# A change to a kernel

A Trainium2 kernel in Tile for eight cores. Each change is traced through the code before it is run; then its result is given, and at the end why.

## The inputs

From the reference program:

~~~python
kernel_name = 'mk_adaln_d1_jaxref_r4_a8c630'
_drawn_inputs = setup_float32
def setup_float32(seed: int=0):
    np.random.seed(seed)
    _w = jnp.asarray
    def _L0_attn_setup():
        import jax, jax.numpy as jnp
        import numpy as np
        B, S, DIM = (2, 512, 256)
        H, DH = (16, 64)
        WIN = 128
        key = jax.random.key(0)
        k1, k2, k3 = jax.random.split(key, 3)
        x = jax.random.normal(k1, (B, S, DIM), dtype=jnp.float32)
        Wqkv = jax.random.normal(k2, (DIM, 3 * H * DH), dtype=jnp.float32) * DIM ** (-0.5)
        Wout = jax.random.normal(k3, (H * DH, DIM), dtype=jnp.float32) * (H * DH) ** (-0.5)
        return {'x': x, 'Wqkv': Wqkv, 'Wout': Wout}
    _L0_attn_in = _L0_attn_setup()
    def _L0_ffn_setup():
        import math
        import jax, jax.numpy as jnp
        import numpy as np
        B, L, D, FF, E, K = (4, 512, 256, 1024, 8, 2)
        CAPACITY_FACTOR = 1.25
        T = B * L
        CAP = math.ceil(CAPACITY_FACTOR * T * K / E)
        key = jax.random.key(0)
        ks = jax.random.split(key, 7)
        return {'h': jax.random.normal(ks[0], (B, L, D), dtype=jnp.float32), 'gate_w': 0.02 * jax.random.normal(ks[1], (E, D), dtype=jnp.float32), 'gate_b': jnp.zeros((E,), dtype=jnp.float32), 'W1': 0.02 * jax.random.normal(ks[2], (E, D, FF), dtype=jnp.float32), 'b1': jnp.zeros((E, FF), dtype=jnp.float32), 'W2': 0.02 * jax.random.normal(ks[3], (E, FF, D), dtype=jnp.float32), 'b2': jnp.zeros((E, D), dtype=jnp.float32)}
    _L0_ffn_in = _L0_ffn_setup()
    _L0_c = _w((lambda *s: np.random.randn(*s).astype(np.float32) * 0.05)(2, 256))
    _L0_wmod = _w((lambda *s: np.random.randn(*s).astype(np.float32) * 0.05)(256, 6 * 256) * 256 ** (-0.5))
    _d = {'L0_attn_x': _L0_attn_in['x'], 'L0_attn_Wqkv': _L0_attn_in['Wqkv'], 'L0_attn_Wout': _L0_attn_in['Wout'], 'L0_ffn_gate_w': _L0_ffn_in['gate_w'], 'L0_ffn_gate_b': _L0_ffn_in['gate_b'], 'L0_ffn_W1': _L0_ffn_in['W1'], 'L0_ffn_b1': _L0_ffn_in['b1'], 'L0_ffn_W2': _L0_ffn_in['W2'], 'L0_ffn_b2': _L0_ffn_in['b2'], 'L0_c': _L0_c, 'L0_wmod': _L0_wmod}
    _x0 = _d['L0_attn_x']
    _d['L0_attn_x'] = jax.random.normal(jax.random.fold_in(jax.random.key(0), 1), (2, 2048, 256), dtype=_x0.dtype)
    del _x0
    return _d
def setup_float32(seed=0):
    import zlib
    import numpy as np
    out = dict(_drawn_inputs(seed))
    spreads = {'L0_ffn_gate_b': (0.0, 0.8), 'L0_ffn_b1': (0.0, 0.8), 'L0_ffn_b2': (0.0, 0.8)}
    factors = {'L0_ffn_gate_w': 5.811, 'L0_ffn_W1': 7.522, 'L0_ffn_W2': 6.024}
    for name, (base, spread) in spreads.items():
        noise = np.random.default_rng([zlib.crc32(name.encode()), seed]).standard_normal(out[name].shape)
        drawn = base * np.exp(spread * noise) if base else spread * noise
        out[name] = jnp.asarray(drawn.astype(out[name].dtype))
    for name, factor in factors.items():
        out[name] = (out[name] * factor).astype(out[name].dtype)
    return out
def setup_inputs():
    return {k: jnp.asarray(v).astype(jnp.bfloat16) for k, v in setup_float32(0).items()}
~~~

## The kernel

This version passes the check below. Parts that the changes do not touch are left out, as marked.

~~~python
import concourse.bass as bass
import concourse.tile as tile
from concourse import mybir
BF = mybir.dt.bfloat16
HF = mybir.dt.float16
F32 = mybir.dt.float32
U32 = mybir.dt.uint32
I32 = mybir.dt.int32
ACTF = mybir.ActivationFunctionType
ALU = mybir.AluOpType
AX = mybir.AxisListType
ENG = mybir.EngineType
# ... lines 13 to 18 left out
def kernel(tc, ins, outs):
# ... lines 20 to 28 left out
    with tc.sbuf_pool(name="const", bufs=1) as cp, tc.sbuf_pool(name="work", bufs=2) as wp, \
            tc.psum_pool(name="ps", bufs=1) as pp:
        bufs = {"s": 3, "a": 4, "acc": 1}
        def psum(tag, shape, dt, name):
            return pp.tile(shape, dt, name=name, tag=tag, bufs=bufs[tag])
# ... lines 34 to 70 left out
        wps_ = psum("s", [128, 512], F32, "warm")
# ... lines 72 to 79 left out
        nc.gpsimd.affine_select(out=ident[:], in_=ones_f[:], compare_op=ALU.is_equal, fill=0.0, base=0,
                                pattern=[[-1, 128]], channel_multiplier=1)
        ones_b = cp.tile([128, 128], BF, name="ones_b")
        nc.vector.memset(ones_b[:], 1.0)
        tri_b = cp.tile([128, 128], BF, name="tri_b")
        nc.gpsimd.affine_select(out=tri_b[:], in_=ones_b[:], compare_op=ALU.is_ge, fill=0.0, base=0,
# ... lines 86 to 88 left out
        iotaS = cp.tile([128, 512], HF, name="iotaS")
        nc.gpsimd.iota(iotaS[:], pattern=[[1, 512]], base=1, channel_multiplier=0, allow_small_or_imprecise_dtypes=True)
        iota1 = cp.tile([128, 256], HF, name="iota1")
# ... lines 92 to 106 left out
        nc.vector.tensor_scalar(out=fmask[:], in0=flag[:], scalar1=-1.0, scalar2=1e30, op0=ALU.add, op1=ALU.mult)
# ... lines 108 to 113 left out
        ident_h = cp.tile([128, 128], HF, name="ident_h")
        nc.vector.tensor_copy(ident_h[:], ident[:])
        ident_b = cp.tile([128, 128], BF, name="ident_b")
        nc.vector.tensor_copy(ident_b[:], ident[:])
        ce = cp.tile([128, 2], F32, name="ce")
        nc.scalar.activation(out=ce[:], in_=cT[:], func=ACTF.Exp, scale=-1.0)
        nc.vector.tensor_scalar(out=ce[:], in0=ce[:], scalar1=1.0, scalar2=None, op0=ALU.add)
        nc.vector.reciprocal(out=ce[:], in_=ce[:])
        sc = cp.tile([128, 2], F32, name="sc")
        nc.vector.tensor_tensor(out=sc[:], in0=cT[:], in1=ce[:], op=ALU.mult)
        scB = cp.tile([128, 2, 128], BF, name="scB")
        nc.vector.tensor_copy(scB[:], sc[:].unsqueeze(2).to_broadcast([128, 2, 128]))
        modT = cp.tile([128, 6, 2], F32, name="modT")
        def mod_cols(m0, m1):
            modp = psum(side[0], [128, 512], F32, "modp")
# ... lines 129 to 135 left out
        sa, sb = modT[:, 0, :], modT[:, 3, :]
        ca1 = cp.tile([128, 2], F32, name="ca1")
        cb1 = cp.tile([128, 2], F32, name="cb1")
        side = ["a"]
        def mod_rows(gp, j, gi):
            for k in range(2):
                nc.tensor.matmul(gp[:, j * 256:(j + 1) * 256], lhsT=scB[:, k, :], rhs=wmod_sb[:, k, gi * 256:(gi + 1) * 256],
                                 start=(k == 0), stop=(k == 1))
        def gate(g, m):
            shape = list(m.shape)
            sg = wp.tile(shape, F32, name="sg%d" % shape[1], bufs=1)
            nc.vector.tensor_scalar(out=sg[:], in0=m, scalar1=0.0, scalar2=2.0, op0=ALU.is_ge, op1=ALU.mult)
            yield
            mag = wp.tile(shape, F32, name="mag%d" % shape[1], bufs=1)
            nc.vector.scalar_tensor_tensor(out=mag[:], in0=sg[:], scalar=-1.0, in1=m, op0=ALU.add, op1=ALU.mult)
# ... lines 151 to 153 left out
            nc.vector.scalar_tensor_tensor(out=g, in0=sg[:], scalar=-1.0, in1=mag[:], op0=ALU.add, op1=ALU.mult)
# ... lines 155 to 157 left out
        h_n = cp.tile([128, 5, 256], HF, name="h_n")
        hT = cp.tile([128, 2, 640], HF, name="hT")
# ... lines 160 to 164 left out
        def ln1(blocks, between=lambda: None):
            n = len(blocks)
            lo, hi = min(blocks), max(blocks) + 1
            rs1 = wp.tile([128, n], F32, name="rs1%d" % lo)
# ... lines 169 to 174 left out
            nmr = wp.tile([128, 1], F32, name="nmr")
            last = blocks[-1]
            nc.vector.scalar_tensor_tensor(out=nmr[:], in0=mv1[:, last, 0:1], scalar=-1.0, in1=rs1[:, last - lo:last - lo + 1],
                                           op0=ALU.mult, op1=ALU.mult)
            for i in blocks[:-1]:
                nc.vector.tensor_scalar(out=h_n[:, i, :], in0=x_sb[:, i, :], scalar1=mv1[:, i, 0:1], scalar2=rs1[:, i - lo:i - lo + 1],
                                        op0=ALU.subtract, op1=ALU.mult)
# ... lines 182 to 185 left out
            for k in range(2):
                yield "psum"
                tp = psum(side[0], [128, 512], HF, "tp")
# ... lines 189 to 194 left out
                else:
                    nc.vector.tensor_scalar(out=dst, in0=src, scalar1=ca1[:, k:k + 1], scalar2=sa[:, k:k + 1],
                                            op0=ALU.mult, op1=ALU.add)
                yield
        def first_mod():
            for _ in mod_cols(0, 4):
                pass
            nc.vector.tensor_scalar(out=ca1[:], in0=modT[:, 1, :], scalar1=1.0, scalar2=None, op0=ALU.add)
            warm(5)
            stats1((3, 4))
        def emit(g, n=1000):
            for _ in range(n):
                if next(g, "end") == "end":
                    return
# ... lines 209 to 215 stand in the diff
                                op0=ALU.mult)
        def v_half(j, hf):
            yield "psum"
            ps = psum(side[0], [128, 512], F32, "vps")
            for k in range(2):
                nc.tensor.matmul(ps[:], lhsT=hT[:, k, j * 128:(j + 1) * 128],
                                 rhs=wqkv_sb[:, k, 2048 + hf * 512:2048 + (hf + 1) * 512], start=(k == 0), stop=(k == 1))
            yield
            dst = v_sb[:, j, hf * 8:hf * 8 + 8, 0:64]
            src = ps[:].rearrange("p (h d) -> p h d", d=64)
            if j == 0 and hf == 0:
                nc.vector.tensor_scalar(out=dst, in0=src, scalar1=flag[:, 0:1], scalar2=None, op0=ALU.mult)
# ... lines 228 to 234 left out
        def qk_pair(hf, p):
            q0 = 256 * hf
            ps = psum("a", [128, 512], F32, "qps")
            for k in range(2):
                nc.tensor.matmul(ps[:, 0:256], lhsT=wqkv_sb[:, k, p * 128:(p + 1) * 128], rhs=hT[:, k, 128 + q0:384 + q0],
                                 start=(k == 0), stop=(k == 1))
            nc.scalar.copy(out=qT[:, p, q0:q0 + 256], in_=ps[:, 0:256])
            k0, k1 = (0, 384) if hf == 0 else (384, 640)
            ps = psum("a", [128, 512], F32, "kps")
            for k in range(2):
                nc.tensor.matmul(ps[:, 0:k1 - k0], lhsT=wqkv_sb[:, k, 1024 + p * 128:1024 + (p + 1) * 128], rhs=hT[:, k, k0:k1],
                                 start=(k == 0), stop=(k == 1))
            nc.vector.tensor_copy(kT[:, p, k0:k1], ps[:, 0:k1 - k0])
        rec_all = cp.tile([128, 2, 8, 2, 2], F32, name="rec_all")
        def attn_scores(hf, p):
            pss = [psum("s", [128, 512], F32, "sps%d" % h) for h in range(2)]
            for (j, i0, i1, s0) in ((0, 0, 1, 0), (1, 0, 2, 1), (2, 1, 2, 3)):
                for h in range(2):
                    r = slice(h * 64, h * 64 + 64)
                    nc.tensor.matmul(pss[h][:, s0 * 128:(s0 + i1 - i0) * 128],
                                     lhsT=kT[r, p, (2 * hf + j) * 128:(2 * hf + j + 1) * 128],
                                     rhs=qT[r, p, (2 * hf + i0) * 128:(2 * hf + i1) * 128], start=True, stop=True)
            pt = wp.tile([128, 2, 2, 2, 128], HF, name="pt", bufs=4)
            for h in range(2):
                nc.scalar.activation(out=pt[:, h].rearrange("p b c d -> p (b c d)"), in_=pss[h][:], func=ACTF.Exp, scale=0.125)
            for b in range(2):
                sgn = 1 if b == 0 else -1
                nc.gpsimd.affine_select(out=pt[:, :, :, b, :], in_=pt[:, :, :, b, :], compare_op=ALU.is_ge, fill=0.0,
# ... lines 263 to 265 left out
        def attn_av(hf, p, pt):
            ops = psum("a", [128, 2, 2, 65], F32, "ops")
# ... lines 268 to 274 left out
            o = wp.tile([128, 2, 128], HF, name="o", bufs=4)
            nc.vector.tensor_tensor(out=o[:].rearrange("q i (h d) -> q i h d", d=64),
                                    in0=ops[:, :, :, 0:64], in1=rec.to_broadcast([128, 2, 2, 64]), op=ALU.mult)
            return o
        def attn_tr(hf, p, o):
            tp = psum("a", [128, 256], HF, "otp")
            for i in range(2):
                nc.tensor.transpose(tp[:, i * 128:(i + 1) * 128], o[:, i, :], ident_h[:])
            oT = wp.tile([128, 256], HF, name="oT", bufs=4)
# ... lines 284 to 289 left out
        oks = {}
        def sums_in_range(hf):
            rec = rec_all[:, hf].rearrange("p a b c -> p (a b c)")
            cl = wp.tile([128, 32], F32, name="cl", bufs=1)
            nc.vector.tensor_scalar(out=cl[:], in0=rec, scalar1=1.0 / 32768.0, scalar2=64.0, op0=ALU.max, op1=ALU.min)
            yield
            eq = wp.tile([128, 32], F32, name="eq", bufs=1)
            nc.vector.tensor_tensor(out=eq[:], in0=cl[:], in1=rec, op=ALU.is_equal)
            yield "psum"
            ps = psum("a", [1, 32], F32, "okp")
            nc.tensor.matmul(ps[:], lhsT=one_c[:], rhs=eq[:], start=True, stop=True)
            yield
            ok = wp.tile([1, 1], I32, name="ok")
            nc.vector.tensor_reduce(out=ok[:], in_=ps[:], op=ALU.min, axis=AX.X)
            yield
            yield
            oks[hf] = nc.values_load_multi_w_load_instructions(ok[0:1, 0:1], min_val=0, max_val=128,
                                                               skip_runtime_bounds_check_because="a count of 128 rows")[1][0]
            yield
        def attend_safe(hf, acc):
            bank, bank2 = [psum("s", [128, 512], F32, "bank%d" % i) for i in range(2)]
            ss = wp.tile([128, 512], F32, name="ss", tag="ohw", bufs=1)
            ptt = wp.tile([128, 512], HF, name="ptt", tag="ohw2", bufs=1)
            o = wp.tile([128, 2, 128], F32, name="so", tag="yb", bufs=1)
            col = wp.tile([128, 4], F32, name="col", bufs=1)
            mx, rc = col[:, 0:2], col[:, 2:4]
            nc.tensor.matmul(acc[:].rearrange("p a b -> p (a b)"), lhsT=wz[:, 0:128], rhs=wz[:], start=True, stop=True)
            qp = wp.tile([128, 256], HF, name="qp", tag="hm0", bufs=2)
            kp = wp.tile([128, 384], HF, name="kp", tag="hm2", bufs=2)
            vp = wp.tile([128, 3, 130], HF, name="vp", tag="hm4", bufs=2)
            wo = wp.tile([128, 256], HF, name="wo", tag="hm6", bufs=2)
            with tc.For_i(0, 8) as p:
                nc.vector.tensor_copy(qp[:], qT[:, bass.ds(p, 1), hf * 256:hf * 256 + 256].rearrange("r o d -> r (o d)"))
                nc.vector.tensor_copy(kp[:], kT[:, bass.ds(p, 1), hf * 256:hf * 256 + 384].rearrange("r o d -> r (o d)"))
                nc.vector.tensor_copy(vp[:], v_sb[:].rearrange("p b h d -> p b (h d)")[:, 2 * hf:2 * hf + 3, bass.ds(p * 130, 130)])
                nc.vector.tensor_copy(wo[:], woutg[:, bass.ds(p, 1), :].rearrange("p o d -> p (o d)"))
                for i in range(2):
# ... lines 327 to 334 left out
                    if kb == 0:
                        nc.vector.tensor_scalar(out=s3[:, :, 0:128], in0=s3[:, :, 0:128], scalar1=fmask[:, 0:1], scalar2=None, op0=ALU.add)
                    for base, sgn in ((-1, 1), (128, -1)):
                        nc.gpsimd.affine_select(out=s3, in_=s3, compare_op=ALU.is_ge, fill=-1e30, base=base,
                                                pattern=[[0, 2], [sgn, 256]], channel_multiplier=-sgn)
                    nc.vector.tensor_reduce(out=mx, in_=s3, op=ALU.max, axis=AX.X)
                    nc.vector.tensor_scalar(out=mx, in0=mx, scalar1=-0.125, scalar2=None, op0=ALU.mult)
# ... lines 342 to 352 left out
                    nc.vector.tensor_tensor(out=o[:, i, :].rearrange("p (h d) -> p h d", h=2), in0=av[:, :, 0:64],
                                            in1=rc.unsqueeze(2).to_broadcast([128, 2, 64]), op=ALU.mult)
                for i in range(2):
                    nc.tensor.transpose(bank[:, i * 128:(i + 1) * 128], o[:, i, :], ident[:])
                nc.vector.tensor_copy(ptt[:, 0:256], bank[:, 0:256])
                for i in range(2):
                    nc.tensor.matmul(acc[:, i, :], lhsT=ptt[:, i * 128:(i + 1) * 128], rhs=wo[:],
                                     start=False, stop=True, skip_group_check=True)
        gwm = cp.tile([128, 2, 8], F32, name="gwm")
# ... lines 362 to 367 stand in the diff
            yield "psum"
            yield from mod_cols(4, 12)
            nc.vector.tensor_scalar(out=cb1[:], in0=modT[:, 4, :], scalar1=1.0, scalar2=None, op0=ALU.add)
# ... lines 371 to 382 stand in the diff
            gwTf = wp.tile([128, 2, 8], F32, name="gwTf", bufs=1)
            sbB = wp.tile([128, 2, 128], F32, name="sbB", bufs=1)
            nc.vector.tensor_copy(sbB[:], sb.unsqueeze(2).to_broadcast([128, 2, 128]))
            yield "psum"
            ps = psum(side[0], [128, 256], BF, "gwp")
            for k in range(2):
                nc.tensor.transpose(ps[:, k * 8:(k + 1) * 8], gw8[:, k * 128:(k + 1) * 128], ident_b[0:8, 0:8])
            nc.tensor.transpose(ps[:, 128:256], b1n[:], ident_b[:])
            yield
            nc.vector.tensor_copy(gwTf[:].rearrange("p a b -> p (a b)"), ps[:, 0:16])
            yield
            nc.vector.tensor_copy(b1f[:].rearrange("p a b -> p (a b)"), ps[:, 128:192])
            yield
            for k in range(2):
                nc.vector.tensor_scalar(out=gwm[:, k, :], in0=gwTf[:, k, :], scalar1=cb1[:, k:k + 1], scalar2=None, op0=ALU.mult)
            yield "psum"
            ps2 = psum(side[0], [128, 512], F32, "cstp")
# ... lines 400 to 402 left out
            nc.vector.tensor_tensor(out=cstB[:], in0=ps2[:, 0:8], in1=gbias[:], op=ALU.add)
            yield
        x1 = cp.tile([128, 4, 256], F32, name="x1")
        h2n = cp.tile([128, 4, 256], F32, name="h2n")
        h2b = cp.tile([128, 4, 256], BF, name="h2b")
        lg = cp.tile([128, 4, 8], F32, name="lg")
        def post(hf, acc):
            bl = slice(2 * hf, 2 * hf + 2)
            nc.vector.tensor_tensor(out=x1[:, bl, :], in0=acc[:], in1=x_sb[:, 1 + 2 * hf:3 + 2 * hf, :], op=ALU.add)
            yield
            st = wp.tile([128, 2, 6], F32, name="st")
            mv = wp.tile([128, 2, 2], F32, name="mv")
            for i in range(2):
                nc.vector.bn_stats(out=st[:, i, :], in_=x1[:, 2 * hf + i, :])
                yield
            for i in range(2):
                nc.vector.bn_aggr(out=mv[:, i, :], in_=st[:, i, :])
            yield
            rs2 = wp.tile([128, 2], F32, name="rs2")
            nc.scalar.activation(out=rs2[:], in_=mv[:, :, 1], func=ACTF.Ln, bias=eps_t[:, 0:1])
            yield
            nc.scalar.activation(out=rs2[:], in_=rs2[:], func=ACTF.Exp, scale=-0.5)
            yield
            yield
            for i in range(2):
                nc.vector.tensor_scalar(out=h2n[:, 2 * hf + i, :], in0=x1[:, 2 * hf + i, :], scalar1=mv[:, i, 0:1],
                                        scalar2=rs2[:, i:i + 1], op0=ALU.subtract, op1=ALU.mult)
                yield
            yield "psum"
            tq = psum("a", [128, 512], F32, "tq")
            for i in range(2):
                for k in range(2):
                    nc.tensor.transpose(tq[:, (2 * i + k) * 128:(2 * i + k + 1) * 128], h2n[:, 2 * hf + i, k * 128:(k + 1) * 128], ident[:])
            yield
            h2T = wp.tile([128, 512], F32, name="h2T", bufs=1)
# ... lines 438 to 445 stand in the diff
                for k in range(2):
                    nc.tensor.matmul(lp[:, i * 8:i * 8 + 8], lhsT=h2T[:, (2 * i + k) * 128:(2 * i + k + 1) * 128], rhs=gwm[:, k, :],
                                     start=(k == 0), stop=(k == 1))
            yield
            yield
            nc.vector.tensor_tensor(out=lg[:, bl, :], in0=lp[:, 0:16].rearrange("p (i e) -> p i e", i=2),
                                    in1=cstB[:].unsqueeze(1).to_broadcast([128, 2, 8]), op=ALU.add)
            yield
        m8 = cp.tile([128, 4, 8], F32, name="m8")
        ix = cp.tile([128, 4, 8], U32, name="ix")
        oh = cp.tile([128, 4, 3, 8], BF, name="oh")
        slot = cp.tile([128, 4, 2], F32, name="slot")
# ... lines 458 to 460 left out
        def routing(hf):
            bl = slice(2 * hf, 2 * hf + 2)
            for i in range(2 * hf, 2 * hf + 2):
                nc.vector.max(out=m8[:, i, :], in_=lg[:, i, :])
            yield
            for i in range(2 * hf, 2 * hf + 2):
                nc.vector.max_index(out=ix[:, i, :], in_max=m8[:, i, :], in_values=lg[:, i, :])
            yield
            nc.vector.tensor_tensor(out=oh[:, bl, 0:2, :], in0=ix[:, bl, 0:2].unsqueeze(3).to_broadcast([128, 2, 2, 8]),
                                    in1=iota8[:].unsqueeze(1).unsqueeze(1).to_broadcast([128, 2, 2, 8]), op=ALU.is_equal)
            yield
            nc.vector.tensor_tensor(out=oh[:, bl, 2, :], in0=oh[:, bl, 0, :], in1=oh[:, bl, 1, :], op=ALU.add)
            yield "psum"
            ps = psum("a", [128, 512], F32, "cps")
            f = lambda i: oh[:, 2 * hf + i].rearrange("p c e -> p (c e)")
            nc.tensor.matmul(ps[:, 48:72], lhsT=ones_b[:], rhs=f(0), start=True, stop=False)
            nc.tensor.matmul(ps[:, 48:72], lhsT=ones_b[:], rhs=f(1), start=False, stop=True)
            nc.tensor.matmul(ps[:, 0:24], lhsT=tri_b[:], rhs=f(0), start=True, stop=True)
            nc.tensor.matmul(ps[:, 24:48], lhsT=ones_b[:], rhs=f(0), start=True, stop=False)
            nc.tensor.matmul(ps[:, 24:48], lhsT=tri_b[:], rhs=f(1), start=False, stop=True)
            yield
            yield
            cc = cc_[hf]
            nc.vector.tensor_copy(cc[:].rearrange("p i f -> p (i f)"), ps[:, 0:72])
            yield
            n_e = cc[:, 2, 16:24]
            nc.vector.tensor_scalar(out=nb[hf][:, 0, :], in0=n_e, scalar1=1.0, scalar2=None, op0=ALU.max)
            inc = wp.tile([128, 8], F32, name="inc")
            nc.vector.tensor_tensor_scan(out=inc[:], data0=n_e, data1=zero8[:], initial=0.0, op0=ALU.add, op1=ALU.add)
            yield
            nc.vector.tensor_tensor(out=nb[hf][:, 1, :], in0=inc[:], in1=n_e, op=ALU.subtract)
            nc.vector.tensor_tensor(out=inc[:], in0=inc[:], in1=n_e, op=ALU.subtract)
            yield
            sl = wp.tile([128, 2, 8], F32, name="sl")
            nc.vector.tensor_tensor(out=sl[:], in0=cc[:, 0:2, 16:24], in1=inc[:].unsqueeze(1).to_broadcast([128, 2, 8]), op=ALU.add)
            yield
            sl2 = wp.tile([128, 2, 2, 8], F32, name="sl2")
            nc.vector.tensor_tensor(out=sl2[:], in0=sl[:].unsqueeze(2).to_broadcast([128, 2, 2, 8]), in1=oh[:, bl, 0:2, :], op=ALU.mult)
            yield
            nc.vector.tensor_reduce(out=slot[:, bl, :], in_=sl2[:], op=ALU.add, axis=AX.X)
            yield
        def probs():
            ex = wp.tile([128, 4, 8], F32, name="ex", bufs=1)
            nc.vector.tensor_tensor(out=ex[:], in0=m8[:], in1=m8[:, :, 0:1].to_broadcast([128, 4, 8]), op=ALU.subtract)
            yield
            nc.scalar.activation(out=ex[:], in_=ex[:], func=ACTF.Exp)
            yield
            yield
            se = wp.tile([128, 4, 1], F32, name="se", bufs=1)
            nc.vector.tensor_reduce(out=se[:], in_=ex[:], op=ALU.add, axis=AX.X)
            yield
            nc.vector.reciprocal(out=se[:], in_=se[:])
            yield
            nc.vector.tensor_tensor(out=prb[:], in0=ex[:, :, 0:2], in1=se[:].to_broadcast([128, 4, 2]), op=ALU.mult)
            yield
        ybT = [cp.tile([128, 2, 768], BF, name="ybT%d" % h) for h in range(2)]
# ... lines 517 to 522 left out
        consts = {key: nc.values_load_multi_w_load_instructions(one_i[0:1, :], engines=[et], min_val=1, max_val=256,
                                                                skip_runtime_bounds_check_because=why)[1]
                  for key, (_, et) in engs.items()}
        def y_psum(tag):
            y = psum(tag, [128, 2, 256], F32, "y_" + tag)
            nc.tensor.matmul(y[:].rearrange("p a b -> p (a b)"), lhsT=wz[:, 0:128], rhs=wz[:], start=True, stop=True)
            ytiles.append(y)
        chain = []
        waiting = []
        def fill(psum_ok=True):
            if waiting and not psum_ok:
                return
            waiting.clear()
            while chain:
                try:
                    if next(chain[0]):
                        waiting.append(1)
                    return
# ... lines 541 to 548 stand in the diff
                hf = self.hf
                self.posr = wp.tile([128, 2, 8], F32, name="posr")
                nc.vector.tensor_tensor(out=self.posr[:], in0=cc_[hf][:, 0:2, 16:24], in1=oh[:, 2 * hf:2 * hf + 2, 2, :], op=ALU.mult)
                ld = lambda r, et, lo, hi: nc.values_load_multi_w_load_instructions(
                    nb[hf][0:1, r, :], engines=[et], min_val=lo, max_val=hi, skip_runtime_bounds_check_because=why)[1]
                self.ns = {key: ld(0, engs[key][1], 1, 256) for key in ("dve", "pe", "act")}
                self.base = ld(1, ENG.Activation, 0, 512)
            def pick(self, e):
                for key in ("dve", "pe", "act"):
# ... lines 558 to 561 left out
                    self.shp[key, e] = eng.shape_register(r)
                    if key == "act":
                        eng.move_shape([self.shp[key, e]], [[(one, n)]])
                    elif key == "pe":
                        self.shp["pe0", e] = eng.shape_register(r + 1)
                        eng.move_shape([self.shp[key, e], self.shp["pe0", e]], [[(one, n)], [(0, n)]])
                    else:
                        self.shp["dve2", e] = eng.shape_register(r + 1)
                        eng.move_shape([self.shp[key, e], self.shp["dve2", e]], [[(one, n)], [(step, 2), (one, n)]])
                sdve = self.shp["dve", e]
                self.ohe[e] = []
                for i in range(2):
                    o = wp.tile([128, 256], BF, name="ohe%d" % i, bufs=3)
                    nc.vector.tensor_scalar(out=o[:].shape_from_register(sdve), in0=iota1[:].shape_from_register(sdve),
                                            scalar1=self.posr[:, i, e:e + 1], scalar2=None, op0=ALU.is_equal)
                    self.ohe[e].append(o)
            def gather(self, e):
                hf, spe = self.hf, self.shp["pe", e]
                ps = psum("a", [128, 2, 256], F32, "xps")
                ohe = self.ohe.pop(e)
                for k in range(2):
                    for i in range(2):
# ... lines 584 to 593 stand in the diff
                xg = self.xg[e]
                hm = self.hm.setdefault(e, [])
                for f in (f0, f0 + 2):
                    on_act = f == f0
                    o = psum("s" if on_act else "a", [128, 2, 256], F32, "hps")
                    for j in range(2):
                        for k in range(2):
                            nc.tensor.matmul(o[:, j, :].shape_from_register(spe), lhsT=w1_sb[:, e, k, (f + j) * 128:(f + j + 1) * 128],
                                             rhs=xg[:, k, :].shape_from_register(spe), start=(k == 0), stop=(k == 1 and on_act))
                        if not on_act:
                            c0 = e * 8 + f + j
                            nc.tensor.matmul(o[:, j, :].shape_from_register(spe), lhsT=b1n[:],
                                             rhs=ident_b[:, c0:c0 + 1].to_broadcast([128, 256]).shape_from_register(self.shp["pe0", e]),
                                             start=False, stop=True)
                    m = wp.tile([128, 2, 256], BF, name="hm%d" % f, bufs=2)
                    if on_act:
# ... lines 610 to 621 stand in the diff
                for f in range(8):
                    nc.tensor.matmul(ytiles[e % 2][:, k, :].shape_from_register(spe), lhsT=w2_sb[:, e, f, k * 128:(k + 1) * 128],
                                     rhs=hm[f].shape_from_register(spe), start=(f == 0), stop=False)
                nc.tensor.matmul(ytiles[e % 2][:, k, :].shape_from_register(spe), lhsT=b2n[:, k * 128:(k + 1) * 128],
                                 rhs=ident_b[:, e:e + 1].to_broadcast([128, 256]).shape_from_register(self.shp["pe0", e]),
                                 start=False, stop=True)
            def store(self, e):
                nc.scalar.copy(out=ybT[self.hf][:, :, bass.ds(self.base[e], 256)], in_=ytiles[e % 2][:])
            def step(self, e):
# ... lines 631 to 648 left out
        cw = cp.tile([128, 4, 2], F32, name="cw")
        def exchange_counts():
            cnt2 = cp.tile([128, 16], F32, name="cnt2")
            nc.vector.tensor_tensor(out=cnt2[:], in0=cc_[0][:, 2, 0:16], in1=cc_[1][:, 2, 0:16], op=ALU.add)
            with tc.collective(replica_groups=[list(range(8))], shared_outs=[every[:]], sems=1) as cc:
                (recv,) = cc.sems
                inc = cc.remote_dma_broadcast_einops(every[:], cnt2[:], remote_sem=recv, repeat="R p f -> S p R f")
                cc.wait_inc(recv, inc, acquire=[every[:]])
            yield
        def keep_weights():
            base = cp.tile([128, 16], F32, name="base")
            ev2 = cp.tile([128, 16, 8], F32, name="ev2")
            nc.vector.tensor_tensor(out=ev2[:], in0=every[:].rearrange("p r f -> p f r"),
                                    in1=ltm[:].unsqueeze(1).to_broadcast([128, 16, 8]), op=ALU.mult)
            yield
            nc.vector.tensor_reduce(out=base[:], in_=ev2[:], op=ALU.add, axis=AX.X)
            yield
            base1 = cp.tile([128, 16], F32, name="base1")
            nc.vector.tensor_tensor(out=base1[:], in0=base[:], in1=cc_[0][:, 2, 0:16], op=ALU.add)
            pos = cp.tile([128, 4, 16], F32, name="pos")
            for hf, b in ((0, base), (1, base1)):
                nc.vector.tensor_tensor(out=pos[:, 2 * hf:2 * hf + 2, :], in0=cc_[hf][:, 0:2, 0:16],
                                        in1=b[:].unsqueeze(1).to_broadcast([128, 2, 16]), op=ALU.add)
                yield
            nc.vector.scalar_tensor_tensor(out=pos[:], in0=pos[:], scalar=CAP, in1=oh[:, :, 0:2, :].rearrange("p i c e -> p i (c e)"),
                                           op0=ALU.is_le, op1=ALU.mult)
            yield
            nc.vector.tensor_reduce(out=cw[:], in_=pos[:].rearrange("p i (c e) -> p i c e", c=2), op=ALU.add, axis=AX.X)
            yield
# ... lines 678 to 703 stand in the diff
        def combine(hf):
            yb = wp.tile([128, 4, 256], BF, name="yb", bufs=1)
            for j in range(2):
                yt = psum("a", [128, 2, 256], BF, "ytp")
                for s in range(2):
                    for k in range(2):
                        q = 2 * j + s
                        nc.tensor.transpose(yt[:, s, k * 128:(k + 1) * 128], ybT[hf][:, k, q * 128:(q + 1) * 128], ident_b[:])
                yield
                nc.vector.tensor_tensor(out=yb[:, 2 * j:2 * j + 2, :], in0=yt[:], in1=gb_b[:].unsqueeze(1).to_broadcast([128, 2, 256]), op=ALU.mult)
                yield
            yield
            for i in range(2):
                ps = psum("a", [128, 256], F32, "fps")
                for s in range(4):
                    nc.tensor.matmul(ps[:], lhsT=ohT[hf][:, s, i * 128:(i + 1) * 128], rhs=yb[:, s, :], start=(s == 0), stop=(s == 3))
                yield
                yield
                nc.vector.tensor_tensor(out=res[hf][:, i, :], in0=ps[:], in1=x1[:, 2 * hf + i, :], op=ALU.add)
                yield
        of = out[:, :, :].rearrange("b s d -> (b s) d").rearrange("(r i p) d -> p r i d", r=8, p=128)
        def send(hf):
            fin = cp.tile([128, 8, 512], BF, name="fin%d" % hf, tag="wqkv_sb" if hf == 0 else "kq")
# ... lines 727 to 736 left out
        pts, os_, oTs, accs = {}, {}, {}, {}
        N = len(seq)
        def at(t, n):
            def rest(psum_ok=False):
                for _ in range(n):
                    fill(psum_ok or t >= N - 1 or side[0] == "acc")
            if t + 1 < N:
                qk_pair(*seq[t + 1])
                rest(True)
            u = t - 2
            if 0 <= u < N:
                os_[u] = attn_av(*seq[u], pts.pop(u))
                rest()
            if t < N:
                pts[t] = attn_scores(*seq[t])
                rest()
            u = t - 3
            if 0 <= u < N:
                oTs[u] = attn_tr(*seq[u], os_.pop(u))
            u = t - 4
            if 0 <= u < N:
                hf, p = seq[u]
                if p == 0:
# ... lines 760 to 766 stand in the diff
        for t in range(12):
            if t == 4:
                side[0] = "a"
            at(t, 1 if t < 10 else 2)
            if 2 <= t < 10:
# ... lines 772 to 778 stand in the diff
        chain.extend([post(0, accs[0]), routing(0)])
        for t in range(12, 17):
            at(t, 2)
        while chain:
            fill()
        ex0.load()
        at(17, 0)
        g1 = sums_in_range(1)
        emit(g1, 2)
        ex0.pick(0)
        ex0.pick(1)
        ex0.gather(0)
        y_psum("a")
        at(18, 0)
        emit(g1)
        ex0.pick(2)
        ex0.gather(1)
        ex0.mm1(0, 0)
# ... lines 797 to 803 stand in the diff
            ex0.step(e)
        while chain:
            fill()
        ex1.load()
        ex1.pick(0)
        ex0.step(8)
# ... lines 810 to 822 stand in the diff
        order.__exit__(None, None, None)
~~~

## The check

Each version is built for the chip and then run in the instruction-level simulator with its race detector on. The run must end, and the outputs must be finite and agree with the reference within bounds. A version can fail by a data race, a semaphore race, a deadlock, NaN or inf, wrong values, a read of memory that it has not written, or a refusal by the build. The simulator fills memory that was never written with NaN and refuses most reads of bytes that still belong to an earlier tile. Tile gives a tile its slot at its first write; tiles of one tag take their slots in the order in which the code first writes them, while other ready work may be reordered; a deadlock over slots is found when the kernel is built.

## Change 1, to the kernel above

~~~diff
--- before.py
+++ after.py
@@ -209,7 +209,7 @@
         stats1((1, 2, 0))
         emit(ln1((1, 2, 0), first_mod))
         qT = cp.tile([128, 8, 512], HF, name="qT", tag="kq")
-        kT = cp.tile([128, 8, 640], HF, name="kT")
+        kT = cp.tile([128, 8, 640], HF, name="kT", tag="kT")
         v_sb = cp.tile([128, 5, 16, 65], HF, name="v_sb")
         nc.gpsimd.memset(v_sb[:, :, :, 64:65], 1.0)
         nc.gpsimd.tensor_scalar(out=v_sb[:, 0, :, 64:65], in0=v_sb[:, 0, :, 64:65], scalar1=flag[:, 0:1], scalar2=None,
@@ -362,6 +362,8 @@
         cstB = cp.tile([128, 8], F32, name="cstB")
         b1f = cp.tile([128, 8, 8], F32, name="b1f")
         gb_b = cp.tile([128, 256], F32, name="gb_b")
+        cbR = cp.tile([128, 256], F32, name="cbR")
+        sbR = cp.tile([128, 256], F32, name="sbR")
         woutg = cp.tile([128, 8, 256], HF, name="woutg")
         ga_b = cp.tile([128, 256], F32, name="ga_b")
         def prep_ga():
@@ -371,12 +373,18 @@
             yield "psum"
             gp = psum(side[0], [128, 512], F32, "gp")
             mod_rows(gp, 0, 2)
+            mod_rows(gp, 1, 4)
+            yield
+            nc.vector.tensor_scalar(out=cbR[:], in0=gp[:, 256:512], scalar1=1.0, scalar2=None, op0=ALU.add)
             yield
             yield from gate(ga_b[:], gp[:, 0:256])
         def prep_gb():
             yield "psum"
             gp = psum(side[0], [128, 512], F32, "gp")
             mod_rows(gp, 0, 5)
+            mod_rows(gp, 1, 3)
+            yield
+            nc.vector.tensor_copy(sbR[:], gp[:, 256:512])
             yield
             yield from gate(gb_b[:], gp[:, 0:256])
         def prep_gate():
@@ -438,8 +446,10 @@
             nc.scalar.copy(out=h2T[:], in_=tq[:])
             for i in range(2):
                 yield
-                nc.vector.tensor_scalar(out=h2b[:, 2 * hf + i, :], in0=x1[:, 2 * hf + i, :], scalar1=mv[:, i, 0:1],
-                                        scalar2=rs2[:, i:i + 1], op0=ALU.subtract, op1=ALU.mult)
+                hm_ = wp.tile([128, 256], F32, name="hmod", bufs=1)
+                nc.gpsimd.tensor_tensor(out=hm_[:], in0=h2n[:, 2 * hf + i, :], in1=cbR[:], op=ALU.mult)
+                yield
+                nc.gpsimd.tensor_tensor(out=h2b[:, 2 * hf + i, :], in0=hm_[:], in1=sbR[:], op=ALU.add)
             yield "psum"
             lp = psum("a", [128, 512], F32, "lp")
             for i in range(2):
@@ -541,8 +551,8 @@
                 except StopIteration:
                     chain.pop(0)
         class Experts:
-            def __init__(self, hf):
-                self.hf = hf
+            def __init__(self, hf, rate):
+                self.hf, self.rate = hf, rate
                 self.shp = {}
                 self.ohe, self.xg, self.hm = {}, {}, {}
             def load(self):
@@ -584,10 +594,8 @@
                         nc.tensor.matmul(ps[:, k, :].shape_from_register(spe), lhsT=h2b[:, 2 * hf + i, k * 128:(k + 1) * 128],
                                          rhs=ohe[i][:].shape_from_register(spe), start=(i == 0), stop=(i == 1))
                 xg = wp.tile([128, 2, 256], BF, name="xg", bufs=3)
-                s1 = self.shp["dve", e]
-                for k in range(2):
-                    nc.vector.tensor_scalar(out=xg[:, k, :].shape_from_register(s1), in0=ps[:, k, :].shape_from_register(s1),
-                                            scalar1=cb1[:, k:k + 1], scalar2=sb[:, k:k + 1], op0=ALU.mult, op1=ALU.add)
+                s2 = self.shp["dve2", e]
+                nc.vector.tensor_copy(xg[:].shape_from_register(s2), ps[:].shape_from_register(s2))
                 self.xg[e] = xg
             def mm1(self, e, f0):
                 spe, sact, sdve2 = self.shp["pe", e], self.shp["act", e], self.shp["dve2", e]
@@ -610,12 +618,13 @@
                         for j in range(2):
                             nc.scalar.activation(out=m[:, j, :].shape_from_register(sact), in_=o[:, j, :].shape_from_register(sact),
                                                  func=ACTF.Relu, bias=b1f[:, e, f + j:f + j + 1])
+                        for _ in range(self.rate[0]):
                             fill()
                     else:
                         nc.vector.tensor_scalar(out=m[:].shape_from_register(sdve2), in0=o[:].shape_from_register(sdve2),
                                                 scalar1=0.0, scalar2=None, op0=ALU.max)
-                        fill()
-                        fill()
+                        for _ in range(self.rate[1]):
+                            fill()
                     hm += [m[:, 0, :], m[:, 1, :]]
             def mm2(self, e, k):
                 spe, hm = self.shp["pe", e], self.hm[e]
@@ -678,26 +687,36 @@
             nc.vector.tensor_tensor(out=cw[:], in0=cw[:], in1=prb[:], op=ALU.mult)
             yield
         ohT = [cp.tile([128, 4, 256], BF, name="ohT%d" % h) for h in range(2)]
+        late = {}
+        def slots(hf):
+            if hf == 0:
+                late["ohs"] = cp.tile([128, 2, 2, 2, 512], BF, name="ohs", tag="kT")
+            ohs_ = late["ohs"]
+            for i in range(2):
+                for ch in range(2):
+                    nc.gpsimd.tensor_scalar(out=ohs_[:, hf, i, ch, :], in0=iotaS[:], scalar1=slot[:, 2 * hf + i, ch:ch + 1], scalar2=None,
+                                            op0=ALU.is_equal)
+                    yield
+        def diagonals(hf):
+            if hf == 0:
+                late["diag"] = wp.tile([128, 4, 2, 128], BF, name="diag", tag="ohw", bufs=1)
+            diag = late["diag"]
+            for i in range(2):
+                for ch in range(2):
+                    b = 2 * hf + i
+                    nc.vector.tensor_scalar(out=diag[:, b, ch, :], in0=ident_b[:], scalar1=cw[:, b, ch:ch + 1], scalar2=None, op0=ALU.mult)
+                yield
         def weights(hf):
-            ohs = wp.tile([128, 2, 512], BF, name="ohw", bufs=1)
-            oht = wp.tile([128, 2, 512], BF, name="ohw2", bufs=1)
-            for i in range(2):
-                b = 2 * hf + i
-                nc.vector.tensor_scalar(out=ohs[:, i, :], in0=iotaS[:], scalar1=slot[:, b, 0:1], scalar2=cw[:, b, 0:1], op0=ALU.is_equal, op1=ALU.mult)
-                yield
-                nc.vector.tensor_scalar(out=oht[:, i, :], in0=iotaS[:], scalar1=slot[:, b, 1:2], scalar2=cw[:, b, 1:2], op0=ALU.is_equal, op1=ALU.mult)
-                yield
-                nc.vector.tensor_tensor(out=ohs[:, i, :], in0=ohs[:, i, :], in1=oht[:, i, :], op=ALU.add)
-                yield
-            yield
+            ohs_, diag = late["ohs"], late["diag"]
             for j in range(2):
-                wps = psum("a", [128, 2, 256], BF, "wps")
+                wps = psum("a", [128, 2, 256], F32, "wps")
                 for s in range(2):
                     for i in range(2):
-                        q = 2 * j + s
-                        nc.tensor.transpose(wps[:, s, i * 128:(i + 1) * 128], ohs[:, i, q * 128:(q + 1) * 128], ident_b[:])
-                yield
-                yield
+                        for ch in range(2):
+                            q = 2 * j + s
+                            nc.tensor.matmul(wps[:, s, i * 128:(i + 1) * 128], lhsT=ohs_[:, hf, i, ch, q * 128:(q + 1) * 128],
+                                             rhs=diag[:, 2 * hf + i, ch, :], start=(ch == 0), stop=(ch == 1))
+                    yield
                 nc.scalar.copy(out=ohT[hf][:, 2 * j:2 * j + 2, :], in_=wps[:])
                 yield
         res = [cp.tile([128, 2, 256], BF, name="res%d" % h) for h in range(2)]
@@ -760,7 +779,7 @@
                     accs[hf] = psum("acc", [128, 2, 256], F32, "acc")
                 attn_proj(p, oTs.pop(u), accs[hf])
             rest(True)
-        ex0, ex1 = Experts(0), Experts(1)
+        ex0, ex1 = Experts(0, (1, 2)), Experts(1, (1, 1))
         qk_pair(0, 0)
         side[0] = "acc"
         chain.extend([prep_ga(), ln1((3, 4)), v_half(3, 0), v_half(3, 1), v_half(4, 0), v_half(4, 1), prep_gate(), prep_gb()])
@@ -772,7 +791,7 @@
                 nc.gpsimd.tensor_tensor(out=woutg[:, t - 2, :], in0=wout_sb[:, t - 2, :], in1=ga_b[:], op=ALU.mult)
             if t == 9:
                 chain.insert(0, sums_in_range(0))
-        while chain:
+        while 0 not in oks:
             fill()
         with tc.If(oks[0] < 128, preferred_fallthrough_block=True):
             attend_safe(0, accs[0])
@@ -797,7 +816,7 @@
         at(19, 0)
         with tc.If(oks[1] < 128, preferred_fallthrough_block=True):
             attend_safe(1, accs[1])
-        chain.extend([post(1, accs[1]), routing(1), probs(), exchange_counts()])
+        chain.extend([post(1, accs[1]), routing(1), probs(), exchange_counts(), slots(0), slots(1)])
         ex0.mm1(0, 4)
         y_psum("acc")
         for e in range(1, 8):
@@ -810,13 +829,13 @@
         ex1.pick(1)
         ex1.gather(0)
         ex0.store(7)
-        chain.extend([keep_weights(), weights(0), weights(1), combine(0)])
+        chain.extend([keep_weights(), diagonals(0), weights(0), combine(0), diagonals(1), weights(1)])
         for e in range(8):
             ex1.step(e)
             if e == 6:
-                while chain:
-                    fill()
                 send(0)
+        while chain:
+            fill()
         ex1.finish()
         emit(combine(1))
         send(1)
~~~

### Trace

1. The diff, in order.
- `kT` gets `tag="kT"`.
- New constants `cbR` and `sbR`, [128,256] F32.
- `prep_ga` and `prep_gb` each compute a second row group in columns 256:512 of `gp`, evacuate it, and gain one `yield`.
- `post` writes `h2b` by two GpSimd ops through a new tile `hmod`.
- `Experts` takes `rate`.
- `gather` evacuates by one copy with `dve2`.
- `mm1` fills by `rate`.
- `weights` becomes `slots` (tile `ohs`, tag "kT"), `diagonals` (tile `diag`, tag "ohw") and matmuls into an F32 `wps`.
- The drain before the first `If` becomes `while 0 not in oks`.
- The ex0 chain gains `slots(0), slots(1)`.
- The ex1 chain is reordered, and the drain before `send(0)` moves after the loop.

2. Tag "kT". kT takes 8 x 640 x 2 = 10240 bytes; `ohs` takes 2 x 2 x 2 x 512 x 2 = 8192 and fits. Could `ohs` be written while kT is still read? The last readers are `attn_scores` at t=15 and `attend_safe(1, accs[1])`. `slots(0)` enters the chain after that `If`, so its first write follows every kT read in code, and the slot release orders it.

3. Row groups. `mod_rows(gp, 1, 4)` reads wmod columns 1024:1280 and `mod_rows(gp, 1, 3)` reads 768:1024, both inside 1536. The modT chunks 4 and 3 feed `cb1` and `sb`, so the indices agree. Both groups share one 2 KiB bank: each runs start, then stop, before the next begins. By the Trainium skill's PSUM page a first matmul clears bits and not data, so the finished first group survives the second group's start.

4. Is `ga_b` written before `woutg` at t=2? Fills: t=0 gives 3, t=1 gives 3, t=2 gives 4, so 10 come before the `woutg` line, and `side[0] == "acc"` lets all of them run. `prep_ga` spends two on "psum", two in `mod_cols(4, 12)`, one on the rows, one on `cbR`, then `gate`: `sg`, `mag`, final write. Lines 151 to 153 can add one more; 10 still covers it, with none to spare.

5. Modulation moved before the gather. `h2n` is (x1 - mean) * rs in F32. `h2b = h2n*cbR + sbR` equals the old `cb1`/`sb` affine, because each valid one-hot column selects one token. All GpSimd operands are SBUF. `hmod` has one buffer; its second use waits for the first `h2b` add. `cbR` and `sbR` come from `prep_ga` and `prep_gb`, which precede `post(0)` in the FIFO chain. The router still takes `gwm` and `cstB`, which fold the same values.

6. `gather`: the `dve2` shape is (step, 2), (one, n), already used for `m` and `o` of the same [128,2,256] shape. The source is F32 PSUM on VectorE, one PSUM input, and the destination is BF in SBUF. Legal, and PE reads only n columns.

7. `weights`. `ohs[tok, slot]` as lhsT times diag(cw) gives [slot, token], summed over two choices: the old transposed weight. Each group of two matmuls has start at ch=0 and stop at ch=1, in sequence. `wps` is 2 x 256 x 4 = 2048 bytes, one bank. `diag` is 4 x 2 x 128 x 2 = 2048 bytes, the size of `ss` under the same tag. `iotaS` reaches 512, exact in fp16. GpSimd writes `ohs` from SBUF only. `slot` comes from `routing(0)`, in the chain before, and from `routing(1)`, earlier in this chain; `cw` comes from `keep_weights`, earlier in the next one.

8. Does `send(0)` read `res[0]` before `combine(0)` writes it? Nexts needed: `keep_weights` 7 (ev2, base, pos twice, compare, reduce, product); `diagonals(0)` 2, total 9; `weights(0)` 3 per j, total 15; `combine(0)` 2 per j for 4, one more, then 3 per i for 6, total 26. The last `res` write lies in the 26th. The chain is empty beforehand, since `while chain` drains it before `ex1.load()`, and no yield here is "psum". Each `mm1` with rate (1, 1) gives 2 fills. The body of `step` is left out; ex0's opening `mm1(0, 0)` and `mm1(0, 4)` indicate two calls per expert, so 4 fills. Steps 0 to 6 give 28, at least 26. First trip covers nexts 1 to 4, step 3 covers 13 to 16, step 6 covers 25 to 28. `diagonals(1)` and `weights(1)` finish by the end of the drain before `combine(1)`.

9. PSUM "a" pressure: `y_psum("a")` holds one of four slots. `wps` lives across two fills, during which one `hps`, and possibly an `xps`, is taken; each has its own evacuation in code order, so three free slots suffice.

10. First `If`. `oks[0]` is set by `sums_in_range(0)`, inserted at the front at t=9; `while 0 not in oks` guarantees it. Leftovers may be `prep_gate` and `prep_gb`; `attend_safe(0)` uses neither, and both precede `post(0)`.

11. Does the leftover hurt tag "acc", with one buffer? `accs[1]` is first written at t=12, where u=8, and needs `accs[0]` released by the x1 add in `post(0)`. Only 6 fills come before it in at(12). If more than about 5 nexts remain ahead, the x1 add stands after the `accs[1]` matmul in code. The add needs only `accs[0]` and `x_sb`, nothing that waits on `accs[1]`, so as other ready work it can go first. A cycle arises only if an issue order is pinned; the object `order` is set in unprinted lines. Leftover count: about 60 attempts through that point against roughly 52 nexts plus skips. Close, and not decidable from the printed lines.

12. The extra yield in `prep_ga` also delays `v_half` by one fill before `attn_av` at t=10. Unprinted yields leave that margin uncounted; about 30 nexts against 38 attempts, less skips, looks sufficient.

13. Space: `cbR`, `sbR` and `hmod` add 3072 bytes per partition; small, and the total cannot be formed.

14. Weighing. No certain fault emerges. The riskiest new access is `send(0)` reading `res[0]`, covered by 28 fills against 26. The main residual risk is the slot wait for `accs[1]` at t=12, a deadlock if the order is pinned and the leftover is long. The forecast is a pass, with that reserve.

Verdict before the run: it passes the check (chance of passing: 66 in 100).

### Result

The version deadlocked.

~~~text
concourse.bass_interp.DeadlockException: Deadlock detected!
Tile acc_1001 (needed by I-1002, InstMatmult from kernel.py::288) is waiting for a slot of tag 'acc' (without tag= or offset=, a tile's tag is its name) of pool 'ps' (bufs=1); all of that tag's slots are held by acc_540.
If the tiles on a line above must be live at the same time, raise bufs= for their tag or give some of them another tag.
Core 0, ins I-1003, InstMatmult from kernel.py::288 deadlocked waiting for instruction I-1002, InstMatmult from kernel.py::288 to start in instruction I-1003
Core 0, ins I-1005, InstMatmult from kernel.py::409 deadlocked waiting for instruction I-1003, InstMatmult from kernel.py::288 to start in instruction I-1005
Core 0, ins I-1006, InstMatmult from kernel.py::409 deadlocked waiting for instruction I-1005, InstMatmult from kernel.py::409 to start in instruction I-1006
Core 0, ins I-1007, InstTensorTensor from kernel.py::411 deadlocked waiting for instruction I-1006, InstMatmult from kernel.py::409 to complete in instruction I-1007
Core 0, ins I-1009, InstMatmult from kernel.py::239 deadlocked waiting for instruction I-1006, InstMatmult from kernel.py::409 to start in instruction I-1009
Core 0, ins I-1009, InstMatmult from kernel.py::239 deadlocked waiting for instruction I-1005, InstMatmult from kernel.py::409 to start in instruction I-1009
Core 0, ins I-1010, InstMatmult from kernel.py::239 deadlocked waiting for instruction I-1009, InstMatmult from kernel.py::239 to start in instruction I-1010
Core 0, ins I-1011, InstTensorCopy from kernel.py::241 deadlocked waiting for instruction I-1010, InstMatmult from kernel.py::239 to complete in instruction I-1011
Core 0, ins I-1011, InstTensorCopy from kernel.py::241 deadlocked waiting for instruction I-1005, InstMatmult from
~~~

## Trying a fix

Step 11 found it: `acc_1001` is `accs[1]`, `acc_540` is `accs[0]`. I-1003 holds back I-1005 and I-1006 (line 409, likely `prep_gate`'s leftover), so I-1007, the `cstB` add, never runs ahead of `post(0)`. The repair must empty the chain before `post(0)` joins; restoring `while chain` does.

~~~diff
--- before.py
+++ after.py
@@ -792,5 +792,5 @@
             if t == 9:
                 chain.insert(0, sums_in_range(0))
-        while 0 not in oks:
+        while chain:
             fill()
         with tc.If(oks[0] < 128, preferred_fallthrough_block=True):
~~~

With the chain empty, `post(0)` is its head, and the first fill of at(12) writes the x1 add ahead of the first `accs[1]` matmul, so the slot is released. The drain still sets `oks[0]`. The risks left are ones the deadlock hid: `res[0]` before `send(0)`, 28 fills against 26 with `step` unprinted, and the delayed `v_half` calls. The counts hold, so a pass is likely. Chance of passing: 86 in 100.

The patched version passed the check.

The run confirms that an emptied chain removes the slot deadlock, and that nothing it hid fails this check; it was not run on a chip. The patch cures the fault but gives up the change's shorter drain. "must empty the chain" is too strong: issuing the x1 add of `post(0)` before `at(12, 2)` would release the slot too. Line 409 is surely `prep_gate`'s: by the hunk headers it is line 401 of the printed kernel, left out but lying between `ps2` and the `cstB` add, which is line 411.

## Why change 1 failed

A single-buffered tag gives its slot to the next tile when the last use of the old one is done. Tile found that wait while ordering the instructions, under an issue order that kept the queues of the matmuls and of the x1 add as the code wrote them. The message shows this for the matmuls; that the x1 add waits in the same way behind the `cstB` add, I-1007, is inferred, since the message as printed does not reach it. `fill` advances `chain[0]` alone, so work left over delays everything appended later. Before the change `while chain:` emptied the chain, and the first fill of `at(12, 2)` issued the x1 add before `attn_proj`.

On a chip. The build stops while the instructions are being ordered, so no program exists and nothing reaches a chip.

The trace in hindsight. Step 11 found the place and the condition, "If more than about 5 nexts remain ahead, the x1 add stands after the `accs[1]` matmul in code", then discounted it because the add "can go first" unless the order is pinned. The message shows instructions waiting for earlier ones to start, so that freedom was not available.

Its count was also too thin. 60 attempts is right (54 before t=12, then 6), but a "psum" yield makes `if waiting and not psum_ok: return` discard attempts. From t=4 the two middle `rest()` calls of a trip pass False, and in `at(12, 2)` only two of the six fills may leave a "psum" wait. The roughly 52 nexts also rest on unprinted yields, so a margin of 8 was not enough to rely on; the message shows that `prep_gate` was still unfinished.

Step 10 took comfort from leftovers that "both precede `post(0)`". That FIFO order is what delays the release. Step 14 named this slot wait as the main residual risk, yet ranked the read in `send(0)` as the riskiest access and forecast a pass. The patched version kept that read as the change wrote it, and passed.

To carry over. When a drain before a single-buffered PSUM tile's next use is cut short, check that the old tile's last use is issued in code before the new tile's first write. Where the issue order is pinned, or may be, do not rely on the scheduler to move it ahead.
